# A change to a kernel

A Trainium2 kernel in raw Bass. Each change is traced through the code before it is run; then its result is given, and at the end why.

## The inputs

From the reference program:

~~~python
kernel_name = 'mk_seq_postln_d1_jaxref_r4_eec7fc'
_drawn_inputs = setup_inputs
def setup_inputs(seed: int=0):
    np.random.seed(seed)
    _w = jnp.asarray
    def _L0_attn_setup():
        import jax, jax.numpy as jnp
        import numpy as np
        B, T, C = (2, 512, 256)
        N_HEAD = 16
        HEAD_DIM = C // N_HEAD
        ATTN_MODE = 'local'
        LOCAL_ATTN_CTX = 64
        def build_mask(n, attn_mode, local_attn_ctx):
            i = jnp.arange(n)[:, None]
            j = jnp.arange(n)[None, :]
            causal = j <= i
            if attn_mode == 'all':
                return causal
            if attn_mode == 'local':
                return causal & (j >= i - local_attn_ctx)
            if attn_mode == 'strided':
                return causal & (j % local_attn_ctx == 0)
            raise ValueError(attn_mode)
        key = jax.random.key(seed)
        k1, k2, k3 = jax.random.split(key, 3)
        s = 0.02
        return {'x': jax.random.normal(k1, (B, T, C), dtype=jnp.float32), 'W_attn': jax.random.normal(k2, (C, 3 * C), dtype=jnp.float32) * s, 'b_attn': jnp.zeros((3 * C,), dtype=jnp.float32), 'W_proj': jax.random.normal(k3, (C, C), dtype=jnp.float32) * s, 'b_proj': jnp.zeros((C,), dtype=jnp.float32)}
    _L0_attn_in = _L0_attn_setup()
    def _L0_ffn_setup():
        import jax, jax.numpy as jnp
        import numpy as np
        LN_EPS = 1e-12
        key = jax.random.key(seed)
        ks = jax.random.split(key, 8)
        B, S, H, I, E = (4, 512, 256, 1024, 8)
        sH = 1.0 / np.sqrt(H)
        sI = 1.0 / np.sqrt(I)
        return {'hidden_states': jax.random.normal(ks[0], (B, S, H), dtype=jnp.float32), 'Wr': jax.random.uniform(ks[1], (E, H), jnp.float32, -sH, sH), 'W1': jax.random.uniform(ks[2], (E, H, I), jnp.float32, -sH, sH), 'b1': jax.random.uniform(ks[3], (E, I), jnp.float32, -sH, sH), 'Wo': jax.random.uniform(ks[4], (I, H), jnp.float32, -sI, sI), 'bo': jax.random.uniform(ks[5], (H,), jnp.float32, -sI, sI), 'gamma': jnp.ones((H,), jnp.float32), 'beta': jnp.zeros((H,), jnp.float32)}
    _L0_ffn_in = _L0_ffn_setup()
    _d = {'L0_attn_x': _L0_attn_in['x'], 'L0_attn_W_attn': _L0_attn_in['W_attn'], 'L0_attn_b_attn': _L0_attn_in['b_attn'], 'L0_attn_W_proj': _L0_attn_in['W_proj'], 'L0_attn_b_proj': _L0_attn_in['b_proj'], 'L0_ffn_Wr': _L0_ffn_in['Wr'], 'L0_ffn_W1': _L0_ffn_in['W1'], 'L0_ffn_b1': _L0_ffn_in['b1'], 'L0_ffn_Wo': _L0_ffn_in['Wo'], 'L0_ffn_bo': _L0_ffn_in['bo'], 'L0_ffn_gamma': _L0_ffn_in['gamma'], 'L0_ffn_beta': _L0_ffn_in['beta']}
    _x0 = _d['L0_attn_x']
    _d['L0_attn_x'] = jax.random.normal(jax.random.fold_in(jax.random.key(seed), 1), (2, 2048, 256), dtype=_x0.dtype)
    del _x0
    return _d
def setup_inputs(seed=0):
    import zlib
    import numpy as np
    out = dict(_drawn_inputs(seed))
    spreads = {'L0_attn_b_attn': (0.0, 0.1),
     'L0_attn_b_proj': (0.0, 0.1),
     'L0_ffn_gamma': (1.0, 0.2),
     'L0_ffn_beta': (0.0, 0.1)}
    factors = {'L0_attn_W_attn': 3.177, 'L0_ffn_b1': 8.0, 'L0_ffn_bo': 5.907}
    for name, (base, spread) in spreads.items():
        noise = np.random.default_rng([zlib.crc32(name.encode()), seed]).standard_normal(out[name].shape)
        drawn = base * np.exp(spread * noise) if base else spread * noise
        out[name] = jnp.asarray(drawn.astype(out[name].dtype))
    for name, factor in factors.items():
        out[name] = (out[name] * factor).astype(out[name].dtype)
    return out
~~~

## The kernel

This version passes the check below. Parts that the changes do not touch are left out, as marked.

~~~python
import concourse.bass as bass
from concourse import mybir
from contextlib import ExitStack
def attention_then_routed_ffn(
    nc: bass.Bass,
    x: bass.AP,
    w_attn: bass.AP,
    b_attn: bass.AP,
    w_proj: bass.AP,
    b_proj: bass.AP,
    w_router: bass.AP,
    w1: bass.AP,
    b1: bass.AP,
    w_out: bass.AP,
    b_out: bass.AP,
    gamma: bass.AP,
    beta: bass.AP,
    out: bass.AP,
):
    f32, f16, bf16 = mybir.dt.float32, mybir.dt.float16, mybir.dt.bfloat16
    i32 = mybir.dt.int32
    ALU = mybir.AluOpType
    ACT = mybir.ActivationFunctionType
    AX = mybir.AxisListType
    P = 128
    B, T, C = x.shape
    E, _, I = w1.shape
    N = B * T
    HEADS = 16
    HD = C // HEADS
    BLK = 64
    SCALE = float(HD) ** -0.5
    TILES = N // P
    SEQ = T // P
    CC = C // P
    PAIRS = HEADS // 2
    STRIPS = PAIRS // CC
    UNITS_T = CC * 2
    STACK = 3 * HD
    MROWS = STACK + BLK
    ALIGNED = 2 * STACK
    LEAD = 4
    VRING = 4
    VW = HD + 1
    IC = I // P
    PARTS_M = 2
    HALF = P // PARTS_M
    PURE, MIXED = TILES, E // 2
    SLOT_TILES = PURE + MIXED
    ENTRIES = PURE + PARTS_M * MIXED
    SOURCES = 3 * E
    WHOLE = (N - E * (P - 1)) // P
    REGION = N + P
    SLOTS = E * REGION + E * P
    W_UP = 64.0
    W_DOWN = 1.0 / W_UP
    EPS_OUTER, EPS_FFN = 1e-5, 1e-12
    ONE, MASKED = 32768.0, -65504.0
    SHUT = -1e30
    ROW = C + 1
    TO_WHOLE = 1.5 * 2 ** 23
    NO_TOKEN = 1 << 20
    UNITS = E * CC
# ... lines 64 to 67 left out
    slots = nc.dram_tensor("slots", [SLOTS, ROW], f32, kind="Internal").ap()
    qk_s = nc.dram_tensor("qk_s", [2, TILES // 2, P, 3, CC, 2 * P], f16, kind="Internal").ap()
    PARTS = ((0, 0, 1), (0, 1, 0))
    def wait(eng, sem, count):
        if not isinstance(count, int) or count > 0:
            eng.wait_ge(sem, count)
    ctx = ExitStack()
    with ctx:
        def sb(name, shape, dt):
            return ctx.enter_context(nc.sbuf_tensor(name, shape, dt))
        def sem(name):
            return ctx.enter_context(nc.semaphore(name))
# ... lines 80 to 108 left out
        before = sb("before", [P, P], bf16)
        ones_b = sb("ones_b", [P, P], bf16)
        fill = sb("fill", [P, ROW], f32)
        power, zero, eps_outer, eps_ffn = (sb(n, [P, 1], f32) for n in ("power", "zero", "eps_outer", "eps_ffn"))
        XRING = 9
# ... lines 114 to 130 left out
        att_part = [sb(f"att_{s}", [P, C], f16) for s in ("hi", "lo")]
        attT = sb("attT", [P, 2, CC, P], f16)
        y = [sb(f"y{k}", [P, C], f32) for k in range(2)]
        stats = sb("stats", [P, 6], f32)
        meanvar = sb("meanvar", [P, 2], f32)
        veps = sb("veps", [P, 1], f32)
        rstd = sb("rstd", [P, 1], f32)
        less_mean = sb("less_mean", [P, 1], f32)
        shift_by = sb("shift_by", [P, 1], f32)
        row = [sb(f"row{k}", [P, ROW], f32) for k in range(2)]
        two_tiles = sb("two_tiles", [P, 1], f32)
        lx = sb("lx", [P, 4, E], f32)
        logits = sb("logits", [P, 2, E], f32)
        desc = sb("desc", [P, E], f32)
        top = sb("top", [P, 2], f32)
        is_top = sb("is_top", [P, 2, E], f32)
        pick = sb("pick", [P, 2, E], f32)
        first = sb("first", [P, 2], f32)
        onehot = sb("onehot", [P, 3, E], bf16)
        place = [sb(f"place{k}", [P, 3, E], f32) for k in range(2)]
# ... lines 151 to 200 left out
        ps = ctx.enter_context(nc.psum_tensor("ps", [P, 8, 512], f32))
        def ps_x(t):
            return ps[:, 0 if t >= LEAD else 4 + t % 2, 0:CC * P].rearrange("p (k t) -> p k t", k=CC)
        def ps_qk(t):
            return ps[:, 6 if t < LEAD and t % 2 else 0, :].rearrange("p (w m t) -> p w m t", w=2, m=CC)
# ... lines 206 to 210 left out
        ps_attT = ps[:, 7, 0:C].bitcast(f16).rearrange("p (s k t) -> p s k t", s=2, k=CC)
# ... lines 212 to 226 left out
        qk_st = [sem(f"qk_st{k}") for k in range(2)]
        stack_ld = [sem(f"stack_ld{k}") for k in range(2)]
        chunk_ld = [sem(f"chunk_ld{k}") for k in range(2)]
        second_ld = [sem(f"second_ld{k}") for k in range(2)]
        vtop_ld = [sem(f"vtop_ld{k}") for k in range(2)]
        vlow_ld = [sem(f"vlow_ld{k}") for k in range(2)]
        w1_ld = [sem(f"w1_ld{k}") for k in range(2)]
        wo_ld = [sem(f"wo_ld{k}") for k in range(4)]
        fill_st, pad_st = sem("fill_st"), sem("pad_st")
        disp_st = [sem(f"disp_st{k}") for k in range(2)]
        consts_done, consts_step, masks_done, zeros_done = sem("consts_done"), sem("consts_step"), sem("masks_done"), sem("zeros_done")
        ident_done, bqk_clear = sem("ident_done"), sem("bqk_clear")
        last_done = sem("last_done")
        window_done = [sem(f"window_done{k}") for k in range(2)]
        whi_done, wlo_done, bqkl_done = sem("whi_done"), sem("wlo_done"), sem("bqkl_done")
        centre_step, turned_out, bias_done, lb_done = sem("centre_step"), sem("turned_out"), sem("bias_done"), sem("lb_done")
        ext_done = sem("ext_done")
        setupT_done, setupT_out = sem("setupT_done"), sem("setupT_out")
        xT_done, xh_done, xl_done = sem("xT_done"), sem("xh_done"), sem("xl_done")
# ... lines 246 to 249 left out
        rden_done, att_done, attT_done, attT_out = sem("rden_done"), sem("att_done"), sem("attT_done"), sem("attT_out")
        ah_done, al_done = sem("ah_done"), sem("al_done")
        proj_done, xrb_done, y_done = sem("proj_done"), sem("xrb_done"), sem("y_done")
        bn_done, mv_done, rstd_done = sem("bn_done"), sem("mv_done"), sem("rstd_done")
        x1_done, number_done, shift_done = sem("x1_done"), sem("number_done"), sem("shift_done")
# ... lines 255 to 274 left out
        QK_LOADS, ATTN_LOADS, SMALL_LOADS, FFN_LOADS = 2, 3, 2, 3
        QK_STORES, ROW_STORES = 6, 3
        N_CONSTS = 1
        def apart(eng):
            eng.wait_ge(attn_w_ld, 16 * ATTN_LOADS)
        def a_tile(t):
            return 0 <= t < TILES
        def upto(t):
            return min(t + 1, TILES)
        FIRST, LAST = -LEAD, TILES + 2
        def unit(step):
            return step % CC, step // CC, 2 * (step % CC) + step // CC
        def window_loads(g):
            return sum(1 + (n > 0) for n in range(g % 2, g + 1, 2))
        def turned(it):
            if it < 0:
                return range(min(it + LEAD + (it > FIRST), LEAD), min(it + LEAD + 2, LEAD))
            return range(it + LEAD, min(it + LEAD + 1, TILES))
        WO_AT, WO_PIECES, FILL_AT, CONSTS_AT = 14, 4, 16, 3
        def wo_piece(it):
            n = (it - WO_AT) // 2 if it % 2 == 0 else -1
            return slice(n * IC // WO_PIECES, (n + 1) * IC // WO_PIECES) if 0 <= n < WO_PIECES else None
        def window_rows(k, b, e, t):
            return ks[k][ALIGNED:P, b, :, :].rearrange("r (i e m) (t n) -> r i e m t n", e=2, m=CC, t=2)[:, :, e, :, t, :]
        def first_block(t, b):
            return b == 0 and t % SEQ == 0
        def walk_slots(body):
            last = SLOT_TILES - 1
            for j in range(-2, last + 3):
                body(j, j % 2, j + 2 <= last, 0 <= j + 1 <= last, 0 <= j <= last, 0 <= j - 1 <= last, 0 <= j - 2 <= last)
        def entries(t):
            return [t] if t < PURE else [PURE + PARTS_M * (t - PURE) + n for n in range(PARTS_M)]
        def landed(t):
            return sum(len(entries(n)) for n in range(t % 2, t + 1, 2))
        block = ctx.enter_context(nc.Block())
        @block.sync
        def _(sp):
# ... lines 312 to 321 left out
            def constant_rows(k):
                sp.dma_start(qs[k][1:ALIGNED:2, :, :],
                             ident_w[0:STACK, :].unsqueeze(1).broadcast_to([STACK, HEADS, 2 * P])).then_inc(rows_st[k], 16)
                sp.dma_start(qs[k][ALIGNED:MROWS, :, :],
                             ident_w[STACK:BLK, :].unsqueeze(1).broadcast_to([BLK - STACK, HEADS, 2 * P]))\
                    .then_inc(rows_st[k], 16)
                sp.dma_start(ks[k][1:ALIGNED:2, :, :, :].rearrange("p b h n -> p (b h) n"),
                             mask_w[STACK:ALIGNED, :].unsqueeze(1).broadcast_to([ALIGNED - STACK, 2 * HEADS, 2 * P]))\
                    .then_inc(rows_st[k], 16)
# ... lines 331 to 333 left out
            def stack_sources(g):
                return (qk_s[w, g].rearrange("(h d) j m n -> (d j) h m n", d=HD) for w in range(2))
            def windows(g, m, new, landing):
                k = g % 2
                dst = ks[k][0:ALIGNED:2, 0, :, :].rearrange("r (h m) n -> r h m n", m=CC)[:, :, m, :]
                sp.dma_start(dst[:, :, BLK:2 * P], new[:, :, m, 0:2 * P - BLK]).then_inc(landing, 16)
                if g > 0:
                    prev = qk_s[1, g - 1].rearrange("(h d) j m n -> (d j) h m n", d=HD)
                    sp.dma_start(dst[:, :, 0:BLK], prev[:, :, m, 2 * P - BLK:2 * P]).then_inc(landing, 16)
            def stacks_begin(g):
                k = g % 2
                sp.wait_ge(qk_st[k], 16 * QK_STORES * (g // 2 + 1))
                wait(sp, st_done, 4 * (2 * g - 2))
                q, new = stack_sources(g)
                sp.dma_start(qs[k][0:ALIGNED:2, :, :].rearrange("r (h m) n -> r h (m n)", m=CC),
                             q.rearrange("r h m n -> r h (m n)")).then_inc(stack_ld[k], 16)
                windows(g, 0, new, stack_ld[k])
            def stacks_end(g):
                k = g % 2
                q, new = stack_sources(g)
                windows(g, 1, new, chunk_ld[k])
                sp.dma_start(ks[k][0:ALIGNED:2, 1, :, :].rearrange("r (h m) n -> r h (m n)", m=CC),
                             new.rearrange("r h m n -> r h (m n)")).then_inc(second_ld[k], 16)
            for it in range(FIRST, LAST + 1):
# ... lines 358 to 397 left out
                if n % 2 == 1 and a_tile(n):
                    g = n // 2
                    for part in range(2):
                        sp.wait_ge(qkl_done if part else qkh_done, n + 1)
                        for w in range(2):
                            for term in range(3):
                                if PARTS[w][term] == part:
                                    sp.dma_start(qk_s[w, g, :, term, :, :].rearrange("p m n -> p (m n)"),
                                                 qk[g % 2][part][:, w, :, :].rearrange("p m n -> p (m n)"))\
                                        .then_inc(qk_st[g % 2], 16)
            sp.wait_ge(slots_known, 1)
            for k in range(2):
                sp.wait_ge(disp_st[k], 16 * TILES // 2)
            def rows_of(dst, t, first, last, landing):
                n = P // len(entries(t))
                for k, no in enumerate(entries(t)):
                    at = sp.value_load(base[0:1, no:no + 1], min_val=0, max_val=SLOTS - n)
                    sp.dma_start(dst[k * n:(k + 1) * n, :], slots[bass.ds(at, n), first:last]).then_inc(landing, 16)
            rows_of(xa[0], 0, 0, C, xa_ld[0])
            rows_of(xa[1], 1, 0, C, xa_ld[1])
            rows_of(xr[0], 0, 0, C, xr_ld[0])
            sp.wait_ge(sT_done, 1)
# ... lines 420 to 444 left out
        def _(pool):
            step = [0]
            def link(ins):
                step[0] += 1
                ins.then_inc(consts_step, 1)
                pool.wait_ge(consts_step, step[0])
# ... lines 451 to 490 left out
            pool.wait_ge(last_done, 1)
            link(nc.gpsimd.memset(fill[:, :], 0.0))
            link(nc.gpsimd.memset(fill[:, C:ROW], float(NO_TOKEN)))
            for k in range(VRING):
                nc.gpsimd.memset(v_odd[k][:, :, :], W_UP)
            nc.gpsimd.memset(v_even[0][:, :, :], 0.0)
            link(nc.gpsimd.memset(ones_b[:, :], 1.0))
            link(nc.gpsimd.affine_select(out=before[:, :], in_=ones_b[:, :], compare_op=ALU.is_ge, fill=0.0,
                                         base=-1, pattern=[[1, P]], channel_multiplier=-1))
            for k in range(2):
                nc.gpsimd.iota(row[k][:, C:ROW], pattern=[[0, 1]], base=k * P, channel_multiplier=1,
                               allow_small_or_imprecise_dtypes=True)
            nc.gpsimd.memset(onehot[:, 0, :], 0.0)
            nc.gpsimd.iota(place[1][:, 2, :], pattern=[[REGION, E]], base=0, channel_multiplier=0,
                           allow_small_or_imprecise_dtypes=True)
            nc.gpsimd.iota(desc[:, :], pattern=[[-1, E]], base=E, channel_multiplier=0,
                           allow_small_or_imprecise_dtypes=True)
            for const, value in ((two_tiles, 2.0 * P), (power, -0.5), (eps_outer, EPS_OUTER)):
                nc.gpsimd.memset(const[:, :], value)
            nc.gpsimd.memset(eps_ffn[:, :], EPS_FFN).then_inc(consts_done, 1)
            pool.wait_ge(consts_done, N_CONSTS)
            for b in range(2):
                for e, t in ((0, 0), (0, 1), (1, 0)):
                    link(nc.gpsimd.tensor_copy(window_rows(1, b, e, t), last_rows[:, b, :, :, :]))
                nc.gpsimd.tensor_copy(window_rows(1, b, 1, 1), last_rows[:, b, :, :, :]).then_inc(window_done[1], 1)
                pool.wait_ge(window_done[1], b + 1)
            pool.wait_ge(attn_w_ld, 16 * ATTN_LOADS)
            for it in range(FIRST, LAST + 1):
                n = it - 1
                if a_tile(n):
                    if n == 0:
                        pool.wait_ge(bias_done, 1)
                    pool.wait_ge(xT_done, n + 1)
                    nc.gpsimd.tensor_tensor(xin[n % XRING], xin[n % XRING], bp[:, :], ALU.add).then_inc(xrb_done, 1)
                n = it - 1
                if a_tile(n):
                    pool.wait_ge(att_done, n + 1)
                    wait(pool, attT_done, n)
                    nc.gpsimd.tensor_copy(att_part[0][:, :], att[:, :]).then_inc(ah_done, 1)
                    pool.wait_ge(ah_done, n + 1)
# ... lines 531 to 533 left out
                if a_tile(n):
                    pool.wait_ge(mv_done, n + 1)
                    wait(pool, x1_done, n)
                    nc.gpsimd.tensor_tensor(less_mean[:, :], zero[:, :], meanvar[:, 0:1], ALU.subtract)
                    nc.gpsimd.tensor_tensor(veps[:, :], meanvar[:, 1:2], eps_outer[:, :], ALU.add)\
                        .then_inc(veps_done, 1)
                    pool.wait_ge(veps_done, n + 1)
                    nc.gpsimd.tensor_tensor(rstd[:, :], veps[:, :], power[:, :], ALU.pow).then_inc(rstd_done, 1)
                    pool.wait_ge(rstd_done, n + 1)
                    nc.gpsimd.tensor_tensor(shift_by[:, :], less_mean[:, :], rstd[:, :], ALU.mult)\
                        .then_inc(shift_done, 1)
                for n in (it - 3, it - 2) if it % 2 == 1 and a_tile(it - 2) and it > 3 else ():
                    wait(pool, disp_st[n % 2], 16 * (n // 2))
                    wait(pool, number_done, n - 2)
                    nc.gpsimd.tensor_tensor(row[n % 2][:, C:ROW], row[n % 2][:, C:ROW], two_tiles[:, :], ALU.add)\
                        .then_inc(number_done, 1)
                for n in (it - 4, it - 3) if it % 2 == 0 else ():
                    if a_tile(n):
                        apart(pool)
                        wait(pool, number_done, n - 1)
                        pool.wait_ge(slot_done, n // 2 + 1)
                        pool.wait_ge(x1_done, n + 1)
                        nc.gpsimd.indirect_dma_start(
                            out=slots, out_offset=bass.IndirectOffsetOnAxis(ap=slot_of[n // 2 % 2][:, n % 2:n % 2 + 1], axis=0),
                            in_=row[n % 2][:, :], in_offset=None, bounds_check=SLOTS - 1, oob_is_err=False)\
                            .then_inc(disp_st[n % 2], 16)
                if it == CONSTS_AT:
                    for start in (region_at[:, :], begin[:, 0:E]):
                        nc.gpsimd.iota(start, pattern=[[REGION, E]], base=0, channel_multiplier=0,
                                       allow_small_or_imprecise_dtypes=True)
                    nc.gpsimd.memset(begin[:, SOURCES:SOURCES + 1], float(E * REGION))
                    nc.gpsimd.iota(entry_no[:, :], pattern=[[0, 1]], base=0, channel_multiplier=1,
                                   allow_small_or_imprecise_dtypes=True)
                    nc.gpsimd.iota(rest_from[:, :, :], pattern=[[0, E], [HALF, PARTS_M]], base=0, channel_multiplier=0,
                                   allow_small_or_imprecise_dtypes=True)
# ... lines 569 to 609 left out
        def _(act):
            act.dma_start(wr_in[:, :], w_router).then_inc(small_ld, 16)
            act.dma_start(b1_in[:, :], b1.rearrange("e (k p) -> (e k) p", p=P)).then_inc(small_ld, 16)
            act.wait_ge(qk_w_ld, 16 * QK_LOADS)
            nc.scalar.activation(wa[0][:, :, 0:2 * C], wa_in[:, :, 0:2 * C], ACT.Copy, scale=W_UP).then_inc(whi_done, 1)
            act.wait_ge(bqk_clear, 1)
            nc.scalar.activation(bqk[0:1, :], bqk_in[:, :], ACT.Copy, scale=W_UP).then_inc(whi_done, 1)
            for it in range(FIRST, LAST + 1):
                def exps(step):
                    u = unit(step)[2]
                    if it == step == 0:
                        for k in range(2):
                            act.wait_ge(rows_st[k], 16 * ROW_STORES)
                            act.wait_ge(window_done[k], 2)
                    act.wait_ge(st_done, 4 * it + step + 1)
                    wait(act, pv_done, CC * (it - 1) + unit(step)[0] + 1)
                    nc.scalar.activation(probs[:, u, :, :, :], ps_t[step].rearrange("p (i e q) -> p i e q", i=STRIPS, e=2),
                                         ACT.Exp, scale=SCALE).then_inc(exp_done, 1)
                def maxima_rows(b):
                    q = qs[it // 2 % 2][ALIGNED:P, :, it % 2 * P + b * BLK:it % 2 * P + b * BLK + BLK]
                    nc.scalar.activation(q.rearrange("p (i h) n -> p i h n", i=STRIPS),
                                         ps_mx.rearrange("p e m n -> p (e m) n").unsqueeze(1)
                                         .broadcast_to([P - ALIGNED, STRIPS, 2 * CC, BLK]),
                                         ACT.Copy, scale=1.0 / ONE).then_inc(mxT_out, 1)
                new, sent = it + LEAD, it - 3
                for t in turned(it):
                    act.wait_ge(xT_done, t + 1)
                    wait(act, v_done, t - 3)
                    nc.scalar.activation(xT[t % 4][0][:, :, :], ps_x(t), ACT.Copy).then_inc(xh_done, 1)
                n = it - 1
                if a_tile(n):
                    piece, cols = n // 2, slice(n % 2 * I // 2, (n % 2 + 1) * I // 2)
                    act.wait_ge(w1_ld[n % 2], 16 * (n // 2 + 1))
                    nc.scalar.activation(w1s[0][:, piece, cols], w1_in[:, cols], ACT.Copy, scale=W_UP)\
                        .then_inc(w1h_done, 1)
                if a_tile(sent):
                    act.wait_ge(y_done, sent + 1)
                    act.wait_ge(shift_done, sent + 1)
                    wait(act, disp_st[sent % 2], 16 * (sent // 2))
                    nc.scalar.activation(row[sent % 2][:, 0:C], y[sent % 2][:, :], ACT.Identity, bias=shift_by[:, :], scale=rstd[:, :])\
                        .then_inc(x1_done, 1)
                if it == FIRST + 1:
                    act.wait_ge(v_w_ld, 16)
                    nc.scalar.activation(wa[0][:, :, 2 * C:3 * C], wa_in[:, :, 2 * C:3 * C], ACT.Copy, scale=W_UP)\
                        .then_inc(whi_done, 1)
                if it == FIRST + 2:
                    act.wait_ge(setupT_done, 1)
                    ps_wrT = ps[:, 1, 0:CC * E].rearrange("p (k e) -> p k e", k=CC)
                    nc.scalar.activation(wa[0][:, :, 3 * C:3 * C + E], ps_wrT, ACT.Copy, scale=W_UP)
                    nc.scalar.activation(wrT[:, :, :], ps_wrT, ACT.Copy)
                    nc.scalar.activation(b1T[:, :], ps[:, 1, P:P + E * IC], ACT.Copy).then_inc(setupT_out, 1)
                if wo_piece(it):
                    act.wait_ge(wo_ld[(it - WO_AT) // 2], 16)
# ... lines 663 to 676 left out
                        .then_inc(v_out, 1)
                if it == 0:
                    act.wait_ge(setupT_done, 3)
                    nc.scalar.activation(wp[0][:, :, C:C + E], ps_wr, ACT.Copy, scale=W_UP).then_inc(ext_done, 1)
                cur = a_tile(it)
                if cur:
                    act.wait_ge(mxT_done, it + 1)
                    maxima_rows(0)
                    maxima_rows(1)
                n = it - 1
                if a_tile(n):
                    act.wait_ge(attT_done, n + 1)
                    wait(act, proj_done, n)
                    nc.scalar.activation(attT[:, :, :, :], ps_attT, ACT.Copy).then_inc(attT_out, 1)
                if cur:
                    exps(0)
                if a_tile(new):
                    act.wait_ge(qk_done, new + 1)
                    wait(act, qk_st[new // 2 % 2], 16 * QK_STORES * (new // 4))
                    nc.scalar.activation(qk[new // 2 % 2][0][:, :, :, new % 2 * P:new % 2 * P + P].rearrange("p w m t -> p (w m) t"),
                                         ps_qk(new).rearrange("p w m t -> p (w m) t"), ACT.Copy, scale=W_DOWN)\
                        .then_inc(qkh_done, 1)
                if it == FIRST + 1:
# ... lines 700 to 708 left out
                if it == 0:
                    act.wait_ge(attn_w_ld, 16 * ATTN_LOADS)
                    nc.scalar.activation(wp[0][:, :, 0:C], wp_in, ACT.Copy, scale=W_UP).then_inc(whi_done, 1)
            def body3(j, p, load, up, down, norm, emit):
                if load:
                    act.wait_ge(sT_done, j + 3)
                    wait(act, h_done, 2 * j + 2)
                    nc.scalar.activation(sT[p][0][:, :, :], ps_sx[p], ACT.Copy).then_inc(sh_done, 1)
                if up:
                    if j + 1 == PURE:
# ... lines 719 to 722 left out
                    for half in range(2):
# ... lines 724 to 735 left out
                        nc.scalar.activation(h[1 - p][0][:, ics[0]:ics[-1] + 1, :],
                                             g[1 - p][:, ics[0]:ics[-1] + 1, :], ACT.Copy).then_inc(hh_done, 1)
            nc.scalar.activation(table_in[:, :], zero[0:1, :], ACT.Gelu)
            act.wait_ge(slots_known, 1)
            walk_slots(body3)
        @block.vector
        def _(dve):
# ... lines 743 to 748 left out
            for it in range(FIRST, LAST + 1):
                def maxima(step):
                    if not a_tile(it):
                        return
                    u = unit(step)[2]
                    dve.wait_ge(s_done, 4 * it + step + 1)
                    wait(dve, mxT_done, it - 1)
                    at = MROWS - ALIGNED + STRIPS * u
                    nc.vector.tensor_reduce(mx[it % 2][:, at:at + STRIPS],
                                            ps_s[step].rearrange("p (i k) -> p i k", k=P), AX.X, ALU.max)\
                        .then_inc(mx_done, 1)
                new, done, old = it + LEAD, it - 1, it - 2
                def router_x(m):
                    dve.wait_ge(v_out, m + 1)
                    wait(dve, lg_done, m - 3)
                    nc.vector.tensor_tensor(lx[:, m % 4, :], ps_v[:, C:C + E], lb[:, :], ALU.add).then_inc(lx_done, 1)
                maxima(0)
                maxima(1)
# ... lines 767 to 771 left out
                if a_tile(old):
                    dve.wait_ge(proj_done, old + 1)
                    dve.wait_ge(xrb_done, old + 1)
                    wait(dve, x1_done, old - 1)
                    nc.vector.scalar_tensor_tensor(y[old % 2][:, :], ps_proj[:, 0:C], W_DOWN, xin[old % XRING],
                                                   ALU.mult, ALU.add).then_inc(y_done, 1)
                    dve.wait_ge(lx_done, old + 1)
                    wait(dve, is_top_done, old // 2)
                    nc.vector.tensor_tensor(logits[:, old % 2, :], ps_proj[:, C:C + E], lx[:, old % 4, :], ALU.add)\
                        .then_inc(lg_done, 1)
                if it == FIRST:
# ... lines 783 to 785 left out
                    dve.wait_ge(small_ld, 16 * SMALL_LOADS)
                    nc.vector.tensor_reduce(wr_mean[:, :], wr_in[:, :], AX.X, ALU.add).then_inc(centre_step, 1)
                    dve.wait_ge(centre_step, 1)
                    nc.vector.tensor_scalar(wr_mean[:, :], wr_mean[:, :], 1.0 / C, None, ALU.mult).then_inc(centre_step, 1)
                    dve.wait_ge(centre_step, 2)
                    nc.vector.tensor_scalar(wr_in[:, :], wr_in[:, :], wr_mean[:, :], None, ALU.subtract).then_inc(centre_step, 1)
                if it == 1:
                    dve.wait_ge(whi_done, 4)
# ... lines 794 to 797 left out
                if it == 0:
                    dve.wait_ge(setupT_done, 3)
                    nc.vector.tensor_tensor(bp[:, :], ps_bp, bp[:, :], ALU.add).then_inc(bias_done, 1)
                    dve.wait_ge(ext_done, 1)
                    nc.vector.scalar_tensor_tensor(wp[1][:, :, C:C + E], ps_wr, W_UP, wp[0][:, :, C:C + E],
                                                   ALU.mult, ALU.subtract).then_inc(ext_done, 1)
                if a_tile(done):
                    dve.wait_ge(pv_done, CC * (done + 1))
                    wait(dve, att_done, done)
                    nc.vector.reciprocal(rden[:, :], ps_num[:, :, HD]).then_inc(rden_done, 1)
                    dve.wait_ge(rden_done, done + 1)
                    wait(dve, al_done, done)
                    nc.vector.tensor_tensor(att[:, :].rearrange("p (h d) -> p h d", d=HD), ps_num[:, :, 0:HD],
                                            rden[:, :].unsqueeze(2).broadcast_to([P, HEADS, HD]), ALU.mult)\
                        .then_inc(att_done, 1)
                if a_tile(old):
                    dve.wait_ge(y_done, old + 1)
                    nc.vector.bn_stats(stats[:, :], y[old % 2][:, :]).then_inc(bn_done, 1)
                    apart(dve)
                    dve.wait_ge(bn_done, old + 1)
                    wait(dve, rstd_done, old)
                    nc.vector.bn_aggr(meanvar[:, :], stats[:, :]).then_inc(mv_done, 1)
                if a_tile(it + 1) and it + 1 > 1:
                    router_x(it + 1)
                pair = old // 2
                if a_tile(old) and old % 2 == 1:
                    dve.wait_ge(lg_done, old + 1)
                    wait(dve, is_top_done, pair)
                    nc.vector.tensor_reduce(top[:, :], logits[:, :, :], AX.X, ALU.max).then_inc(top_done, 1)
                    dve.wait_ge(top_done, pair + 1)
                    wait(dve, pick_done, pair)
                    nc.vector.tensor_tensor(is_top[:, :, :], logits[:, :, :], top[:, :].unsqueeze(2).broadcast_to([P, 2, E]),
                                            ALU.is_equal).then_inc(is_top_done, 1)
                    dve.wait_ge(is_top_done, pair + 1)
                    wait(dve, first_done, pair)
                    nc.vector.tensor_tensor(pick[:, :, :], is_top[:, :, :], desc[:, :].unsqueeze(1).broadcast_to([P, 2, E]),
                                            ALU.mult).then_inc(pick_done, 1)
                    dve.wait_ge(pick_done, pair + 1)
                    nc.vector.tensor_reduce(first[:, :], pick[:, :, :], AX.X, ALU.max).then_inc(first_done, 1)
                    dve.wait_ge(first_done, pair + 1)
                    wait(dve, rank_done, pair)
                    wait(dve, placed_done, pair)
                    nc.vector.tensor_tensor(onehot[:, 1:3, :], desc[:, :].unsqueeze(1).broadcast_to([P, 2, E]),
                                            first[:, :].unsqueeze(2).broadcast_to([P, 2, E]), ALU.is_equal)\
                        .then_inc(onehot_done, 1)
                if a_tile(done):
                    piece, cols = done // 2, slice(done % 2 * I // 2, (done % 2 + 1) * I // 2)
                    dve.wait_ge(w1h_done, done + 1)
                    nc.vector.scalar_tensor_tensor(w1s[1][:, piece, cols], w1_in[:, cols], W_UP,
                                                   w1s[0][:, piece, cols], ALU.mult, ALU.subtract)\
                        .then_inc(w1l_done, 1)
                if a_tile(old) and old % 2 == 1:
                    dve.wait_ge(rank_done, pair + 1)
                    nc.vector.tensor_tensor(place[pair % 2][:, :, :], ps_rank,
                                            place[1 - pair % 2][:, 2:3, :].broadcast_to([P, 3, E]), ALU.add)\
                        .then_inc(place_done, 1)
                    dve.wait_ge(place_done, pair + 1)
                    dve.wait_ge(onehot_done, pair + 1)
                    nc.vector.tensor_tensor(placed[:, :, :], place[pair % 2][:, 0:2, :], onehot[:, 1:3, :], ALU.mult)\
                        .then_inc(placed_done, 1)
                    apart(dve)
                    dve.wait_ge(placed_done, pair + 1)
                    for k in range(2):
                        wait(dve, disp_st[k], 16 * (pair - 1))
                    nc.vector.tensor_reduce(slot_of[pair % 2][:, :], placed[:, :, :], AX.X, ALU.max).then_inc(slot_done, 1)
                if it == 0:
                    dve.wait_ge(setupT_done, 4)
                    nc.vector.tensor_copy(bpT, ps_bT[1]).then_inc(turned_out, 1)
                if a_tile(new):
                    dve.wait_ge(qkh_done, new + 1)
                    wait(dve, qk_st[new // 2 % 2], 16 * QK_STORES * (new // 4))
                    hi, lo = (qk[new // 2 % 2][s][:, :, :, new % 2 * P:new % 2 * P + P].rearrange("p w m t -> p (w m) t")
                              for s in range(2))
# ... lines 871 to 891 left out
                if it == 0:
                    dve.wait_ge(setupT_done, 5)
                    nc.vector.tensor_scalar(lb[:, :], ps_lb, W_UP, None, ALU.mult).then_inc(lb_done, 1)
                    dve.wait_ge(lb_done, 1)
                    dve.wait_ge(v_out, 1)
                    nc.vector.tensor_tensor(lx[:, 0, :], lx[:, 0, :], lb[:, :], ALU.add).then_inc(lx_done, 1)
                    router_x(1)
                if wo_piece(it):
# ... lines 900 to 903 left out
            def link(ins):
                step[0] += 1
                ins.then_inc(table_step, 1)
                dve.wait_ge(table_step, step[0])
            def find(upto, number, size, out):
                link(nc.vector.scalar_tensor_tensor(shift[:, :], upto[:, :], -float(size), begin[:, :], ALU.mult, ALU.add))
                nc.vector.tensor_tensor(adds[:, 0, :], shift[:, 1:SOURCES + 1], shift[:, 0:SOURCES], ALU.subtract)
                link(nc.vector.tensor_scalar(passed[:, :], upto[:, 1:SOURCES + 1], number[:, :], None, ALU.is_le))
                link(nc.vector.tensor_tensor(added[:, :, :], passed[:, :].unsqueeze(1).broadcast_to([P, 2, SOURCES]),
                                             adds[:, :, :], ALU.mult))
                link(nc.vector.tensor_reduce(out[:, :], added[:, :, :], AX.X, ALU.add))
                nc.vector.scalar_tensor_tensor(out[:, 0:1], number[:, :], float(size), out[:, 0:1], ALU.mult, ALU.add)\
                    .then_inc(entries_known, 1)
            def write_table(k, a, b):
                dve.wait_ge(table_turned, k + 1)
                nc.vector.tensor_copy(table[:, :, a:b], ps_table[k][:, :, 0:b - a]).then_inc(slots_known, 1)
# ... lines 920 to 950 left out
                def split(t, buf, half):
                    a, b = half * IC // 2, (half + 1) * IC // 2
                    dve.wait_ge(hh_done, 2 * t + 1 + half)
                    wait(dve, ffn_done, t - 1)
                    nc.vector.tensor_tensor(h[buf][1][:, a:b, :], g[buf][:, a:b, :], h[buf][0][:, a:b, :],
                                            ALU.subtract).then_inc(hl_done, 1)
# ... lines 957 to 1006 left out
        def _(pe):
            mm = nc.tensor.matmul
            def product(dst, left, right, start=True, stop=True):
                terms = [(l, r) for k in range(len(left)) for l, r in
                         ((left[k][0], right[k][0]), (left[k][1], right[k][0]), (left[k][0], right[k][1]))]
                for n, (l, r) in enumerate(terms):
                    last = mm(dst, l, r, start=start and n == 0, stop=stop and n == len(terms) - 1)
                return last
            def queries(t, c, i, e, b):
                return qs[t // 2 % 2][:, CC * (2 * i + e) + c, t % 2 * P + b * BLK:t % 2 * P + b * BLK + BLK]
            def keys(t, c, i, e, b):
                return ks[t // 2 % 2][:, b, CC * (2 * i + e) + c, t % 2 * P:t % 2 * P + P]
# ... lines 1019 to 1211 left out
            TURNS, AHEAD = 17, 3
# ... lines 1213 to 1227 left out
                def weights(s, e, k, ic):
                    return w1s[s][:, bass.ds(e * CC + k, 1), ic * P:(ic + 1) * P].rearrange("p a i -> p (a i)")
                if down:
                    wait(pe, y2_done, j - 1)
                def output(first, last):
                    for n in range(first, last):
                        ic, (hs, ws) = n // 3, ((0, 0), (1, 0), (0, 1))[n % 3]
                        if n in (0, 3 * IC // 2):
                            pe.wait_ge(hl_done, 2 * j + 1 + (n > 0))
                        ins = mm(ps_y[p], h[p][hs][:, ic, :], wo[ws][:, ic, :], start=n == 0, stop=n == 3 * IC - 1)
                        if n == 3 * IC - 1:
                            ins.then_inc(ffn_done, 1)
                def turns(g):
                    return max(g - AHEAD, 0) * TURNS // (IC * CC - AHEAD)
# ... lines 1242 to 1261 left out
            def turn_table(k):
                pe.wait_ge(entries_known, k + 1)
                for n in range(2):
                    last = nc.tensor.transpose(ps_table[k][:, n, :], entry[k][:, n:n + 1], ident[:, :])
                last.then_inc(table_turned, 1)
# ... lines 1267 to 1271 left out
_INS = ['L0_attn_x', 'L0_attn_W_attn', 'L0_attn_b_attn', 'L0_attn_W_proj', 'L0_attn_b_proj', 'L0_ffn_Wr',
        'L0_ffn_W1', 'L0_ffn_b1', 'L0_ffn_Wo', 'L0_ffn_bo', 'L0_ffn_gamma', 'L0_ffn_beta']
_OUTS = [((2, 2048, 256), 'float32')]
def kernel(**inputs):
# ... lines 1276 to 1281 left out
    for name in _INS:
        a = _np.ascontiguousarray(inputs[name])
        arrays[f"in_{name}_dram"] = a
        args.append(nc.dram_tensor(f"in_{name}_dram", a.shape, _mybir.dt.from_np(a.dtype), kind="ExternalInput").ap())
    for i, (shape, dtype) in enumerate(_OUTS):
        dt = _mybir.dt.from_np(_np.dtype(dtype))
        args.append(nc.dram_tensor(f"out_{i}_dram", shape, dt, kind="ExternalOutput").ap())
# ... lines 1289 to 1293 left out
~~~

## The check

Each version is built for the chip and then run in the instruction-level simulator with its race detector on. The run must end, and the outputs must be finite and agree with the reference within bounds. A version can fail by a data race, a semaphore race, a deadlock, NaN or inf, wrong values, a read of memory that it has not written, or a refusal by the build. The simulator fills memory that was never written with NaN and refuses most reads of bytes that still belong to an earlier tile. The race detector takes semaphore waits and drains, with what follows from them, as order. Queue order serves between TensorE's matmuls and transposes, except in the row-tile case below; on another engine it does not order a compute instruction's write after an earlier compute instruction's read, whatever the distance. It also counts as data races, when nothing orders them, two engines on one PSUM bank and 32-partition quadrant, reads included; two matmuls from different row tiles of one tiling mode into one bank and quadrant; and two Pool instructions in which different Q7 cores both read or both write the same 16 partitions, the cores being counted from each operand's start partition. A wait on an engine's compute instruction covers its earlier compute instructions. Most reads of SBUF or PSUM bytes last written under another tensor's name are refused, padding included.

## Change 1, to the kernel above

~~~diff
--- before.py
+++ after.py
@@ -39,6 +39,7 @@
     STACK = 3 * HD
     MROWS = STACK + BLK
     ALIGNED = 2 * STACK
+    ROWS = 4
     LEAD = 4
     VRING = 4
     VW = HD + 1
@@ -137,8 +138,8 @@
         rstd = sb("rstd", [P, 1], f32)
         less_mean = sb("less_mean", [P, 1], f32)
         shift_by = sb("shift_by", [P, 1], f32)
-        row = [sb(f"row{k}", [P, ROW], f32) for k in range(2)]
-        two_tiles = sb("two_tiles", [P, 1], f32)
+        row = [sb(f"row{k}", [P, ROW], f32) for k in range(ROWS)]
+        ring_step = sb("ring_step", [P, 1], f32)
         lx = sb("lx", [P, 4, E], f32)
         logits = sb("logits", [P, 2, E], f32)
         desc = sb("desc", [P, E], f32)
@@ -497,7 +498,7 @@
             link(nc.gpsimd.memset(ones_b[:, :], 1.0))
             link(nc.gpsimd.affine_select(out=before[:, :], in_=ones_b[:, :], compare_op=ALU.is_ge, fill=0.0,
                                          base=-1, pattern=[[1, P]], channel_multiplier=-1))
-            for k in range(2):
+            for k in range(ROWS):
                 nc.gpsimd.iota(row[k][:, C:ROW], pattern=[[0, 1]], base=k * P, channel_multiplier=1,
                                allow_small_or_imprecise_dtypes=True)
             nc.gpsimd.memset(onehot[:, 0, :], 0.0)
@@ -505,7 +506,7 @@
                            allow_small_or_imprecise_dtypes=True)
             nc.gpsimd.iota(desc[:, :], pattern=[[-1, E]], base=E, channel_multiplier=0,
                            allow_small_or_imprecise_dtypes=True)
-            for const, value in ((two_tiles, 2.0 * P), (power, -0.5), (eps_outer, EPS_OUTER)):
+            for const, value in ((ring_step, float(ROWS * P)), (power, -0.5), (eps_outer, EPS_OUTER)):
                 nc.gpsimd.memset(const[:, :], value)
             nc.gpsimd.memset(eps_ffn[:, :], EPS_FFN).then_inc(consts_done, 1)
             pool.wait_ge(consts_done, N_CONSTS)
@@ -542,20 +543,20 @@
                     pool.wait_ge(rstd_done, n + 1)
                     nc.gpsimd.tensor_tensor(shift_by[:, :], less_mean[:, :], rstd[:, :], ALU.mult)\
                         .then_inc(shift_done, 1)
-                for n in (it - 3, it - 2) if it % 2 == 1 and a_tile(it - 2) and it > 3 else ():
-                    wait(pool, disp_st[n % 2], 16 * (n // 2))
-                    wait(pool, number_done, n - 2)
-                    nc.gpsimd.tensor_tensor(row[n % 2][:, C:ROW], row[n % 2][:, C:ROW], two_tiles[:, :], ALU.add)\
+                for n in (it - 3, it - 2) if it % 2 == 1 and a_tile(it - 2) and it - 3 >= ROWS else ():
+                    pool.wait_ge(disp_st[n % 2], 16 * ((n - ROWS) // 2 + 1))
+                    wait(pool, number_done, n - ROWS)
+                    nc.gpsimd.tensor_tensor(row[n % ROWS][:, C:ROW], row[n % ROWS][:, C:ROW], ring_step[:, :], ALU.add)\
                         .then_inc(number_done, 1)
                 for n in (it - 4, it - 3) if it % 2 == 0 else ():
                     if a_tile(n):
                         apart(pool)
-                        wait(pool, number_done, n - 1)
+                        wait(pool, number_done, n - ROWS + 1)
                         pool.wait_ge(slot_done, n // 2 + 1)
                         pool.wait_ge(x1_done, n + 1)
                         nc.gpsimd.indirect_dma_start(
                             out=slots, out_offset=bass.IndirectOffsetOnAxis(ap=slot_of[n // 2 % 2][:, n % 2:n % 2 + 1], axis=0),
-                            in_=row[n % 2][:, :], in_offset=None, bounds_check=SLOTS - 1, oob_is_err=False)\
+                            in_=row[n % ROWS][:, :], in_offset=None, bounds_check=SLOTS - 1, oob_is_err=False)\
                             .then_inc(disp_st[n % 2], 16)
                 if it == CONSTS_AT:
                     for start in (region_at[:, :], begin[:, 0:E]):
@@ -645,8 +646,8 @@
                 if a_tile(sent):
                     act.wait_ge(y_done, sent + 1)
                     act.wait_ge(shift_done, sent + 1)
-                    wait(act, disp_st[sent % 2], 16 * (sent // 2))
-                    nc.scalar.activation(row[sent % 2][:, 0:C], y[sent % 2][:, :], ACT.Identity, bias=shift_by[:, :], scale=rstd[:, :])\
+                    wait(act, disp_st[sent % 2], 16 * ((sent - ROWS) // 2 + 1))
+                    nc.scalar.activation(row[sent % ROWS][:, 0:C], y[sent % 2][:, :], ACT.Identity, bias=shift_by[:, :], scale=rstd[:, :])\
                         .then_inc(x1_done, 1)
                 if it == FIRST + 1:
                     act.wait_ge(v_w_ld, 16)
@@ -683,11 +684,6 @@
                     act.wait_ge(mxT_done, it + 1)
                     maxima_rows(0)
                     maxima_rows(1)
-                n = it - 1
-                if a_tile(n):
-                    act.wait_ge(attT_done, n + 1)
-                    wait(act, proj_done, n)
-                    nc.scalar.activation(attT[:, :, :, :], ps_attT, ACT.Copy).then_inc(attT_out, 1)
                 if cur:
                     exps(0)
                 if a_tile(new):
@@ -817,6 +813,10 @@
                     dve.wait_ge(bn_done, old + 1)
                     wait(dve, rstd_done, old)
                     nc.vector.bn_aggr(meanvar[:, :], stats[:, :]).then_inc(mv_done, 1)
+                if a_tile(done):
+                    dve.wait_ge(attT_done, done + 1)
+                    wait(dve, proj_done, done)
+                    nc.vector.tensor_copy(attT[:, :, :, :], ps_attT).then_inc(attT_out, 1)
                 if a_tile(it + 1) and it + 1 > 1:
                     router_x(it + 1)
                 pair = old // 2
~~~

### Trace

1. The diff, hunk by hunk.
- `ROWS = 4` is a new constant.
- `row` grows from two to four `[P, ROW]` f32 buffers; `two_tiles` becomes `ring_step`, same shape.
- The iota that numbers the rows runs for k = 0..3, base `k * P`.
- The memset puts `float(ROWS * P)` = 512 in `ring_step`.
- Pool's renumbering starts at `it - 3 >= ROWS`, indexes `n % ROWS`, and waits `disp_st[n % 2]` for `16 * ((n - ROWS) // 2 + 1)` and `number_done` for `n - ROWS`.
- The indirect dispatch waits `number_done` for `n - ROWS + 1` and reads `row[n % ROWS]`; it still increments `disp_st[n % 2]`.
- ScalarE's row write waits `16 * ((sent - ROWS) // 2 + 1)` and targets `row[sent % ROWS]`.
- The `attT` copy out of PSUM bank 7 leaves ScalarE.
- It returns on VectorE after `bn_aggr`, still incrementing `attT_out`.

2. Row numbers. The iota gives tiles 0..3 the bases 0, 128, 256, 384. Tile 4 reuses `row[0]` and adds 512, giving 512 = 4*128; tile 31 uses `row[3]` after seven additions, 384 + 3584 = 3968 = 31*128. The largest value is 4095, exact in f32. The iotas and the `ring_step` memset precede the memset carrying `.then_inc(consts_done, 1)`, and `pool.wait_ge(consts_done, N_CONSTS)` covers them. The new names `row2`, `row3` and `ring_step` are therefore written first. Growth is 2*257*4 = 2056 bytes a partition; the total cannot be formed.

3. Renumbering trips. `it` = 7 gives n = 4, 5; `it` = 17 gives 14, 15; `it` = 33 gives 30, 31, with `a_tile(31)` true. Before n = 4 the `number_done` wait is 0 and skipped; before n = 5 it is 1, before n = 14 it is 10, before n = 31 it is 27. Each equals the additions made so far. Dispatch of n = 3 needs 0, of n = 4 needs 1, of n = 31 needs 28 in total. The addition for an even n is at `it` = n + 3 and its dispatch at n + 4; for an odd n they are at n + 2 and n + 3. Pool issues every addition before the dispatch that waits on it, so this count closes at 28 additions.

4. ScalarE's row count. For `sent` = 0, 1 the expression is -16, for 2, 3 it is 0, all skipped by `wait`; for 4, 5 it is 16; for 31 it is 16*14. By number, 16 is meant to be tile 0 on `disp_st[0]` and tile 1 on `disp_st[1]`, the previous users of `row[0]` and `row[1]`. The arithmetic names the right tile. Does a semaphore value of 16 prove that this tile's DMA landed?

5. Which increments can be under way on `disp_st[0]`? Dispatch 0 is issued at `it` = 4 and dispatch 2 at `it` = 6, both with `.then_inc(disp_st[n % 2], 16)`. Pool's waits in front of dispatch 2 are `number_done` for 2 - 4 + 1 = -1 (skipped), `slot_done` for 2, and `x1_done` for 3.

6. Do those waits imply dispatch 0 is complete? `slot_done` = 2 is the VectorE reduce of pair 1, in front of which stands `wait(dve, disp_st[k], 16 * (pair - 1))` with count 0, skipped. `x1_done` = 3 is ScalarE's `sent` = 2, whose dispatch wait is now 0, skipped. In the old text `sent` = 2 waited 16, and Pool's renumbering of n = 2 at `it` = 5 also waited 16; either serialized dispatches 0 and 2. Both are gone. The `apart` wait concerns `attn_w_ld` only. No printed line orders dispatch 0's completion before dispatch 2's issue.

7. First consumers. At `it` = 7 Pool runs `pool.wait_ge(disp_st[0], 16)` for n = 4, after issuing dispatch 2 at `it` = 6. ScalarE waits 16 for `sent` = 4, and VectorE waits `16 * (2 - 1)` for pair 2 before overwriting `slot_of[0]`. With dispatches 0 and 2 in flight, some of the 16 increments can be dispatch 2's. The Trainium skill's DMA page says exactly this: a shared semaphore's wait can pass before the earlier DMA has fully landed because the next one's early engine completions fill the count, and two DMAs on one queue are not ordered in completion. Issue order on Pool does not rescue it.

8. Does the pattern persist? For n = 6 at `it` = 9 the wait is 32, for dispatches 0 and 2; dispatch 4 was issued at `it` = 8. Before dispatch 4, `number_done` >= 1 implies the 16 wait only, so 2 and 4 may overlap. On `disp_st[1]`, dispatch 3 is issued at `it` = 6 beside dispatch 1, and the wait for 16 at n = 5 has the same defect. The end wait `16 * TILES // 2` = 256 is every increment and is sound. The finding follows from the waits and increments, independent of timing.

9. The moved copy. `ps_attT` is read as f16 from PSUM, which VectorE may do at element alignment, and written to f16 SBUF with matching `[P, 2, CC, P]` shapes. `wait(dve, proj_done, done)` asks for `old + 1`, already waited for by the `y` instruction, so old readers of `attT` are finished. `dve.wait_ge(attT_done, done + 1)` orders the transposes' write before the read. One engine increments `attT_out`, once a tile, so its count is unchanged.

10. Could the move deadlock? VectorE issues `att_done` for `done` earlier in the same trip. Pool then makes `att_part[0]`, with the low part among lines left out, and its earlier dispatch waits are on prior trips. ScalarE no longer stalls there. The TensorE order of the `attT` transposes against its waits on VectorE's later work is left out (lines 1019 to 1211), so no cycle can be shown. Whether a left-out TensorE wait on `attT_out` also relied on covering earlier ScalarE work is likewise not shown.

11. Weighing. Row values, number counts and operand legality hold. The certain fault is that two dispatches can be outstanding on one `disp_st` semaphore while a wait names only the first one's total. It is first met at `it` = 7 in the waits for 16 on `disp_st`. The overwrite of `row[0]` that it should protect is the consequence, but the wait itself is the ambiguous point. The forecast is a semaphore race.

Verdict before the run: it fails with a semaphore race (chance of passing: 7 in 100).

### Result

The version failed with a semaphore race.

~~~text
SemaphoreRace: Activation (I-4489) waits for semaphore $130 disp_st0 >= 16, which can be met by Pool (I-2800) (incremented it to 16) and also by Pool (I-2842) (incremented it to 32): on hardware the wait may pass after either.
~~~

## Trying a fix

Steps 5 to 7 found this. `disp_st0 >= 16` is ScalarE's row wait; Pool I-2800 and I-2842 are dispatches 0 and 2, on one semaphore with nothing that orders dispatch 0's completion before dispatch 2's issue. Each of the four `row` buffers needs its own completion semaphore, with every counted wait following it.

~~~diff
--- before.py
+++ after.py
@@ -235,5 +235,5 @@
         wo_ld = [sem(f"wo_ld{k}") for k in range(4)]
         fill_st, pad_st = sem("fill_st"), sem("pad_st")
-        disp_st = [sem(f"disp_st{k}") for k in range(2)]
+        disp_st = [sem(f"disp_st{k}") for k in range(ROWS)]
         consts_done, consts_step, masks_done, zeros_done = sem("consts_done"), sem("consts_step"), sem("masks_done"), sem("zeros_done")
         ident_done, bqk_clear = sem("ident_done"), sem("bqk_clear")
@@ -408,6 +408,6 @@
                                         .then_inc(qk_st[g % 2], 16)
             sp.wait_ge(slots_known, 1)
-            for k in range(2):
-                sp.wait_ge(disp_st[k], 16 * TILES // 2)
+            for k in range(ROWS):
+                sp.wait_ge(disp_st[k], 16 * TILES // ROWS)
             def rows_of(dst, t, first, last, landing):
                 n = P // len(entries(t))
@@ -545,5 +545,5 @@
                         .then_inc(shift_done, 1)
                 for n in (it - 3, it - 2) if it % 2 == 1 and a_tile(it - 2) and it - 3 >= ROWS else ():
-                    pool.wait_ge(disp_st[n % 2], 16 * ((n - ROWS) // 2 + 1))
+                    pool.wait_ge(disp_st[n % ROWS], 16 * (n // ROWS))
                     wait(pool, number_done, n - ROWS)
                     nc.gpsimd.tensor_tensor(row[n % ROWS][:, C:ROW], row[n % ROWS][:, C:ROW], ring_step[:, :], ALU.add)\
@@ -558,5 +558,5 @@
                             out=slots, out_offset=bass.IndirectOffsetOnAxis(ap=slot_of[n // 2 % 2][:, n % 2:n % 2 + 1], axis=0),
                             in_=row[n % ROWS][:, :], in_offset=None, bounds_check=SLOTS - 1, oob_is_err=False)\
-                            .then_inc(disp_st[n % 2], 16)
+                            .then_inc(disp_st[n % ROWS], 16)
                 if it == CONSTS_AT:
                     for start in (region_at[:, :], begin[:, 0:E]):
@@ -647,5 +647,5 @@
                     act.wait_ge(y_done, sent + 1)
                     act.wait_ge(shift_done, sent + 1)
-                    wait(act, disp_st[sent % 2], 16 * ((sent - ROWS) // 2 + 1))
+                    wait(act, disp_st[sent % ROWS], 16 * (sent // ROWS))
                     nc.scalar.activation(row[sent % ROWS][:, 0:C], y[sent % 2][:, :], ACT.Identity, bias=shift_by[:, :], scale=rstd[:, :])\
                         .then_inc(x1_done, 1)
@@ -858,6 +858,6 @@
                     apart(dve)
                     dve.wait_ge(placed_done, pair + 1)
-                    for k in range(2):
-                        wait(dve, disp_st[k], 16 * (pair - 1))
+                    for k in (2 * pair - 4, 2 * pair - 3):
+                        wait(dve, disp_st[k % ROWS], 16 * (k // ROWS + 1))
                     nc.vector.tensor_reduce(slot_of[pair % 2][:, :], placed[:, :, :], AX.X, ALU.max).then_inc(slot_done, 1)
                 if it == 0:
~~~

Dispatch n + 4 follows Pool's wait for dispatch n, so increments on each semaphore are serialized. ScalarE's and VectorE's waits precede, through `x1_done` and `slot_done`, the next increment on theirs. Eight dispatches per semaphore total 128, and VectorE still waits for both tiles of pair - 2. Risks are two more semaphores, a left-out use of `disp_st`, and a hidden fault around the moved `attT` copy; a pass is likelier than not. Chance of passing: 77 in 100.

The patched version passed the check.

The pass confirms that one semaphore per row buffer removes the reported race, and that the counts, two more semaphores and the moved `attT` copy hold in the simulator; the patched version was not run on a chip. It cures the fault and gives up no part of the change: dispatches 0 and 2 may still overlap. The cause's "needs its own completion semaphore" is too strong, since a Pool wait for dispatch 0 before dispatch 2 would also serve, at the price of that overlap. No hunk was tested alone.

## Why change 1 failed

The deciding rule is from the Trainium skill's DMA page: when two DMAs in flight share a semaphore, a wait for the first one's total can pass early on the other's increments. Before the change, ScalarE's row write for tile 2 and Pool's renumbering of tile 2 each waited for dispatch 0 ahead of dispatch 2. A chip would be exposed too: ScalarE could overwrite `row[0]` while dispatch 0 still reads it (not run).

The trace in hindsight. Step 6 decided it, by showing that nothing orders dispatch 0's completion before dispatch 2's issue; step 7 listed the waits that this breaks, ScalarE's among them. Step 10 left a deadlock and TensorE's left-out waits open; the patched version keeps the moved `attT` copy, and its pass settles them for the simulator only. The `disp_st[1]` and later-trip cases of step 8 are not in the message, and the same repair removes them.

To carry over. When a ring of buffers filled or drained by DMAs is deepened, check whether the semaphores were deepened with it: a wait for one DMA's total is sound if the next DMA on that semaphore is issued after the earlier one's completion was waited for.
